# A change to a kernel

A Trainium2 kernel in Tile. Each change is traced through the code before it is run; then its result is given, and at the end why.

## The inputs

From the reference program:

~~~python
kernel_name = 'mk_adj_resnorm_d4_adj_128_351ec7'
~~~

The reference program's inputs, by name, type and shape:

~~~text
x: float32 [4096, 128]
adj: float32 [4096, 4096]
L0_gnn_W: float32 [128, 128]
L0_gnn_a: float32 [256, 1]
L1_gnn_W0: float32 [3, 128, 256]
L1_gnn_b0: float32 [256]
L1_gnn_W1: float32 [3, 256, 128]
L1_gnn_b1: float32 [128]
L2_gnn_weight: float32 [128, 128]
L2_gnn_att_src: float32 [1, 4, 32]
L2_gnn_att_dst: float32 [1, 4, 32]
L2_gnn_bias: float32 [128]
L3_gnn_W_self: float32 [128, 128]
L3_gnn_W_neigh: float32 [128, 128]
~~~

## The kernel

This version passes the check below. Parts that the changes do not touch are left out, as marked.

~~~python
from collections import deque
from contextlib import ExitStack
import numpy as np
import concourse.bass as bass
import concourse.tile as tile
from concourse import mybir
from concourse.masks import make_identity
from concourse._compat import with_exitstack
F32 = mybir.dt.float32
BF16 = mybir.dt.bfloat16
I32 = mybir.dt.int32
U16 = mybir.dt.uint16
# ... lines 13 to 17 left out
P = 128
IB = 512
TB = IB // P
# ... lines 21 to 26 left out
NEAR = 6
QT = 3
SLOTS = QT * P
MOST = 24
REST = MOST - NEAR
PAIRED = [0, 1, 2]
LAST = [0, 1]
# ... lines 34 to 37 left out
def adj_resnorm_d4(ctx: ExitStack, tc: tile.TileContext, x_in, xT_in, adj, adjT, pairs, diag_in, w0g, w0gT, a0, w1a, b1a,
                   w1b, b1b, w2, w2T, att_src, att_dst, b2, w3s, w3n, out):
    nc = tc.nc
    N, F = x_in.shape
    NT = N // P
# ... lines 43 to 49 left out
    state = ctx.enter_context(tc.tile_pool(name="state", bufs=1))
# ... lines 51 to 77 left out
    def later_inputs():
        for t, src in ((B1A, b1a), (B1B, b1b), (W2, w2), (ATS, att_src.rearrange("o h f -> (h f) o")),
                       (ATD, att_dst.rearrange("o h f -> (h f) o")), (B2R, b2.to_broadcast([P, F])), (W2S[:, 0:F], w2T),
                       (W3[:, 0, :], w3n), (W3[:, 1, :], w3s)):
            tc.keep_in_program_order(nc.sync.dma_start(t, src))
    def later_constants(psum, name):
        with tc.tile_pool(name="setup", bufs=1) as pool:
            att = pool.tile([P, 2, H], F32, name="att")
            nc.vector.memset(att, 0.0)
            for h in range(H):
                hp = slice(h * FO, (h + 1) * FO)
                for s, v in enumerate((ATS, ATD)):
                    tc.keep_in_program_order(nc.vector.tensor_copy(att[hp, s, h:h + 1], v[hp, :]))
# ... lines 91 to 96 left out
            rows = pool.tile([96, H], F32, name="rows")
            nc.vector.tensor_reduce(rows, ident[0:96, :].rearrange("p (q c) -> p c q", q=4)[:, 0:H, 0:3], AX.X, ALU.add)
            nc.vector.tensor_copy(selD, rows[:, :, None].to_broadcast([96, H, P]))
            tc.keep_in_program_order(nc.vector.tensor_tensor(W3[:, 1, :], W3[:, 1, :], ident, ALU.add))
# ... lines 101 to 112 left out
    def chunk(pool, src, ib, c, name="chunk", pinned=False):
        t = pool.tile([P, TB, IB], F32, name=name)
        r = nc.sync.dma_start(t, src[ib, c])
        if pinned:
            tc.keep_in_program_order(r)
# ... lines 118 to 233 left out
    def layer0(ld, ps_acc, ps_tr, ps_mm):
        with tc.tile_pool(name="l0", bufs=1) as l0, tc.tile_pool(name="l0w", bufs=2) as l0w, \
                tc.tile_pool(name="l0k", bufs=3) as l0k, \
                tc.tile_pool(name="ps_den", bufs=2, space=PSUM) as ps_den:
# ... lines 238 to 261 left out
            def masks(a, pinned=False):
                pos = l0w.tile([P, TB, IB], BF16, name="pos", bufs=5)
                r = nc.vector.tensor_scalar(pos, a, 0.0, None, op0=ALU.is_gt)
                if pinned:
                    tc.keep_in_program_order(r)
# ... lines 267 to 296 left out
            takes = deque()
            def first_list(i, a):
                top, at = firsts
                rows = a
                if i < NB - 1:
                    while takes:
                        takes.popleft()()
                    rows = x[:, i % 2 * (NT // 2):(i % 2 + 1) * (NT // 2), :].rearrange("p (k t) f -> p k (t f)", k=TB)
                    nc.scalar.copy(rows, a)
                def take(k):
                    row = rows[:, k, :]
# ... lines 308 to 311 left out
                    nc.vector.max_index(at[:, k, i, :], top[:, k, i, :], row)
                for k in range(TB):
                    takes.append(lambda k=k: take(k))
                if i == NB - 1:
                    while takes:
                        takes.popleft()()
# ... lines 318 to 321 left out
            def in_order(r):
                if ordered:
                    if ordered[-1] is not None:
# ... lines 325 to 360 left out
            def scores(i, pe):
# ... lines 362 to 364 left out
                sums = columns(parts)
                nc.vector.tensor_copy(e[:, tb], sums[:, :, 0])
                nc.vector.tensor_copy(den[:, tb], sums[:, :, 1])
                nc.vector.tensor_copy(degrees[0][:, tb], sums[:, :, 2])
# ... lines 369 to 376 left out
            for i in range(2):
# ... lines 378 to 380 left out
                known = []
                for n, j in enumerate(order):
# ... lines 383 to 398 left out
                    elif takes and i and n > 1:
                        takes.popleft()()
# ... lines 401 to 403 left out
                    if j <= i and p is None and n > 0:
                        p = ps_acc.tile([P, IB], F32, name="pacc")
                    if j < i:
                        known.append((j, a))
                    while n > 0 and known:
                        j, a = known.pop(0)
# ... lines 410 to 414 left out
            def sums_of(i, j, pe, first, last, pool=ld, name="chunk"):
# ... lines 416 to 421 left out
                elif takes:
                    takes.popleft()()
# ... lines 424 to 427 left out
            for i in range(2, NB):
# ... lines 429 to 437 left out
                def sums(group, first=False):
                    got = []
                    for n, j in enumerate(group):
# ... lines 441 to 444 left out
                        else:
                            got.append(sums_of(i, j, pe, first and n == 0, j == i and i in (2, NB - 1)))
                        if i == 2 and first:
                            keep_busy(lambda k: got[-1][2][:, k, :], TB)
                    if first and len(waiting) == 2:
                        keep(*waiting[1], rest[2], True)
                    return got
                def products(got, before=0):
                    for n, (j, a, _) in enumerate(got):
# ... lines 454 to 461 left out
                products(sums(groups[0], True), 1)
                second = sums(groups[1])
# ... lines 464 to 469 left out
                for n, group in enumerate(groups[2:], 3):
                    got = sums(group)
                    products(got)
                    if n == len(groups):
                        above_product(*owed[-1], kept[owed[-1]])
                        rest = (i, p, pe, got[-1][1], got[-1][2])
# ... lines 476 to 478 left out
                if i == 7:
                    tc.keep_in_program_order(nc.sync.dma_start(x, x_in.rearrange("(t p) f -> p t f", p=P)))
# ... lines 481 to 484 left out
            def finish(i):
                tb = slice(i * TB, (i + 1) * TB)
                nc.vector.tensor_add(den[:, tb], columns(edges[:, i * IB:(i + 1) * IB])[:, :, 1], den[:, tb])
                z = small.tile([P, TB], F32, name="z")
                nc.vector.tensor_scalar_max(z, den[:, tb], 1e-27)
                nc.vector.reciprocal(z, z)
                nc.vector.scalar_tensor_tensor(z, den[:, tb], 0.0, z, op0=ALU.is_gt, op1=ALU.mult)
                q = transpose4(ps_tr, "ptr", lambda k: numT[:, (i * TB + k) * P:(i * TB + k + 1) * P], in_order)
                for k in range(TB):
                    t = i * TB + k
                    nc.vector.scalar_tensor_tensor(x[:, t, :], q[:, k, :], z[:, k:k + 1], x[:, t, :],
                                                   op0=ALU.mult, op1=ALU.add)
                    stats(x[:, t, :], t)
            again = [(i, j) for i in range(NB - 3) for j in range(i + 3, NB)]
            finished, todo, ends = [], [], []
            rows = {}
            def step(after=0):
                if len(ends) > after:
                    i = ends.pop(0)
                    if i is not None:
                        normalize_x(i, ps_tr, "ptr", in_order)
                if todo:
                    finished.append(todo.pop(0))
                    finish(finished[-1])
# ... lines 509 to 511 left out
            for g in range(0, len(again), 2):
                got = []
                for i, j in again[g:g + 2]:
                    a = chunk(ld, adjT, i, j)
                    if j == i + 3:
                        rows[i] = (ps_mm.tile([P, IB], F32, name="pmm") if i == 1 else ps_den.tile([P, IB], F32, name="pden")), None
                    edge_sums(rows[i][0], masks(a), j, xp, j == i + 3, j == NB - 1)
                    got.append((i, j, a))
# ... lines 520 to 524 left out
                for n, (i, j, a) in enumerate(got):
# ... lines 526 to 528 left out
                    if j == i + 3:
                        rows[i] = rows[i][0], ps_acc.tile([P, IB], F32, name="pacc")
                    product(rows[i][1], j, a, j == i + 3, j == NB - 1)
                    if j == 3:
                        scores(NB - 1, rest[2])
                    if j == NB - 1:
                        add(i, rows[i][1], rows[i][0])
# ... lines 536 to 544 left out
            while todo or ends:
# ... lines 546 to 560 left out
    def network(usual):
        with ExitStack() as whole:
            enter = lambda **kw: whole.enter_context(tc.tile_pool(reuse_waits="tile", **kw))
            with ExitStack() as first, ExitStack() as l1h_pool:
                ps_acc, ps_tr, ps_mm = [first.enter_context(tc.tile_pool(name=n, bufs=2, space=PSUM, reuse_waits="tile"))
# ... lines 566 to 619 left out
                pairs = {c: lists.pairs(c) for c in PAIRED} if usual else {}
                def fetch(c, n):
                    for _ in range(n):
                        next(pairs[c], None)
                made = lists.build(0) if usual else None
                done = []
                def beside_first(ib, n, c, a):
                    if 0 < c < FAR[0] or ib in LAST and c in FAR:
                        lists.take(ib, c, a)
                    if (len(done), n) in ((1, 0), (1, 4), (2, 0)):
                        next(made)
                    if len(done) > 2 and n == 3:
                        tc.keep_in_program_order(lists.pause(t1[:, done[-1] * TB, 0:1]))
                        fetch(0, TB * 9 // 4)
                for ib, blk, p in propagate(lambda jt: x[:, jt, :], finished, seen=beside_first, blocks=[2, 3, 0, 4, 5, 1, 6, 7]):
# ... lines 635 to 637 left out
                    done.append(ib)
                    if usual:
                        lists.store(2, ib, t1)
                v = state.tile([P, NT, F], F32, name="v")
                def t2_of(t2T, p, cols):
                    return nc.vector.scalar_tensor_tensor(t2T, p, 2.0, xT[:, cols], op0=ALU.mult, op1=ALU.subtract)
                def second_end(ib, t2T):
                    blk = slice(ib * IB, (ib + 1) * IB)
                    for hh in range(HH):
                        ph = ps_mm.tile([P, IB], F32, name="pmm")
                        for k, r in enumerate((xT[:, blk], t1T[:, blk], t2T)):
                            nc.tensor.matmul(ph, W1A[:, k, hh * P:(hh + 1) * P], r, start=k == 0, stop=k == 2)
                        elu(hT[:, hh, blk], ph, B1A[:, hh:hh + 1], B1N[:, hh:hh + 1])
                    q = ps_tr.tile([P, TB, F], F32, name="ptr")
                    for k in range(TB):
                        for hh in range(HH):
# ... lines 654 to 661 stand in the diff
                    t2T = l1w.tile([P, IB], F32, name="t2T")
                    r = t2_of(t2T, p, blk)
                    if usual:
                        lists.chained(r)
                    second_end(ib, t2T)
                t1_pool.close()
                w = state.tile([P, NT, F], F32, name="w", tag="yn")
# ... lines 669 to 675 stand in the diff
                def times_w1(p, ib):
                    for hh in range(HH):
                        nc.tensor.matmul(p, W1B[:, HH + hh, :], hT[:, hh, ib * IB:(ib + 1) * IB], start=False, stop=False)
                for ib, blk, p in propagate(lambda jt: v[:, jt, :], beside=times_w1, seen=third, blocks=[b for b in range(NB) if not usual or b not in PAIRED]):
                    lvT = l1w.tile([P, IB], F32, name="t2T")
                    nc.scalar.copy(lvT, p)
                    q = transpose4(ps_tr, "ptr", lambda k: lvT[:, k * P:(k + 1) * P])
# ... lines 683 to 688 stand in the diff
                        nc.tensor.matmul(ph, wd[:, hh, :], hT[:, hh, blk], start=hh == 0, stop=hh == HH - 1)
                    nc.scalar.copy(h0T[:, blk], ph)
            if usual:
                sparse_layers(enter, lists, w, h0T)
                return
            factors = enter(name="factors", bufs=1)
            rdeg = factors.tile([P, NT], F32, name="rdeg")
            es = factors.tile([P, NT, H], F32, name="es")
            cs = factors.tile([P, NT, H], F32, name="cs")
            deg = factors.tile([P, NT, NW + 1], F32, name="deg")
            ps_nd = enter(name="ps_nd", bufs=1, space=PSUM)
            ps_a = [enter(name="ps_a", bufs=1, space=PSUM)]
            ps_p = enter(name="ps_p", bufs=1, space=PSUM)
# ... lines 702 to 707 left out
            def block_end(ib, p):
# ... lines 709 to 743 left out
                for half in range(2):
# ... lines 745 to 755 left out
                    for pn, at in zip(pns, range(half + 1 - len(pns), half + 1)):
                        two = slice(ib * TB + 2 * at, ib * TB + 2 * at + 2)
                        nc.scalar.activation(cs[:, two, :], pn[:, :, F:F + H], AF.Exp, scale=0.2)
                        nc.scalar.activation(es[:, two, :], pn[:, :, F:F + H], AF.Exp, scale=0.8)
                        for k in range(2):
                            t = ib * TB + 2 * at + k
# ... lines 762 to 784 left out
            class Pass:
                def __init__(self, blocks, heads):
# ... lines 787 to 790 left out
                    self.D, self.made = None, 0
                    self.sums = ps_nd
# ... lines 793 to 813 left out
                def targets(self, parts=range(4)):
                    if self.D is None:
                        self.D = l2w.tile([P, 4, IB], F32, name="D", bufs=2)
                    size = 2 if self is passes[2] else 1
                    for some in (parts[i:i + size] for i in range(0, len(parts), size)):
                        ds = []
                        for q, (pool, name) in zip(some, ((ps_x, "px"), (ps_p, "pp"))):
# ... lines 821 to 824 left out
                        for q, d in zip(some, ds):
                            nc.scalar.copy(self.D[:, q, :], d)
                            self.made += 1
                def step(self, nt, a, ap):
                    assert self.made == 4
# ... lines 830 to 837 left out
                    if self.wide:
                        t, t2 = flat(tau), flat(tau2)
                        only = self is passes[1] and layer1_done
# ... lines 841 to 850 left out
                def product(self, is_den, nt, r):
                    if nt == 0 and is_den:
                        self.den = self.sums.tile([P, IB], F32, name="den")
                    elif nt == 0:
                        self.num = self.sums.tile([P, IB], F32, name="num")
                    acc = self.den if is_den else self.num
                    for q, (head, _) in enumerate(self.parts):
                        nc.tensor.matmul(acc[32 * q:32 * q + 32, :], weights(nt, head, is_den), r[:, q, :],
                                         start=nt == 0, stop=nt == NT - 1)
                    if nt == NT - 1:
                        if is_den:
                            self.nd = (acc3[:, 0:WB].rearrange("p (q i) -> p q i", q=2) if self is passes[1]
                                       else l2w.tile([P, 2, IB], F32, name="nd"))
                        nc.scalar.copy(self.nd[:, int(is_den), :], acc)
                def finish(self):
                    more = (ps_p, "pp") if self in passes[0:2] else (ps_nd, "den") if self is passes[-1] else None
                    turn = lambda pool, name, i: transpose4(pool, name, lambda k: self.nd[:, i, k * P:(k + 1) * P])
                    if self in passes[2:-1]:
                        yield
                    q = turn(ps_x, "px", 1)
                    if more:
                        qn = turn(*more, 0)
                    yield
                    rd = small.tile([P, TB, 4], F32, name="rd")
                    nc.vector.reciprocal(rd, q.rearrange("p k (g f) -> p k g f", f=FO)[:, :, :, 0])
                    if not more:
                        qn = turn(ps_x, "px", 0)
                        yield
                    z = l2w.tile([P, TB, 4, FO], F32, name="z")
                    nc.vector.tensor_mul(z.rearrange("p k q f -> p (k q) f"), qn.rearrange("p k (g f) -> p (k g) f", f=FO),
                                         rd.rearrange("p k g -> p (k g)")[:, :, None].to_broadcast([P, TB * 4, FO]))
                    n, f = len(self.blocks), slice(self.heads[0] * FO, (self.heads[-1] + 1) * FO)
                    for i, b in enumerate(self.blocks):
                        xb = x[:, b * TB:(b + 1) * TB, f].rearrange("p k (h f) -> p k h f", f=FO)
                        eng = nc.vector if self is passes[-1] else nc.gpsimd
                        eng.tensor_tensor(xb, z.rearrange("p k (h b) f -> p k h b f", b=n)[:, :, :, i, :], xb, ALU.add)
                    yield
# ... lines 888 to 923 left out
            def layer3_product(blocks):
                first, last = blocks[0] == 0, blocks[-1] == NB - 1
                done = None
                for ib in range(NB):
                    parts = 2 if last and ib == NB - 1 else 1
                    n = IB // parts
                    for lo in range(0, IB, n):
# ... lines 931 to 933 left out
                        for c in blocks:
                            if lo == 0:
                                a = chunk(ld, adjT, ib, c)
                            for k in range(TB):
# ... lines 938 to 940 left out
                                if done and k == 1:
                                    layer3_out(done)
                                    done = None
# ... lines 944 to 948 left out
                        if last:
                            done = range((ib * IB + lo) // P, (ib * IB + lo + n) // P)
                        yield True
                if done:
                    layer3_out(done)
# ... lines 954 to 976 left out
            with tc.manual_schedule(engines={mybir.EngineType.PE, mybir.EngineType.DVE, mybir.EngineType.Activation,
                                             mybir.EngineType.Pool}):
                chains = deque()
                pieces = deque()
                behind = deque()
# ... lines 982 to 985 left out
                passes[0].sums = ps_first
                todo = deque((p, nt) for nt in range(NT) for p in passes[0:2])
                todo += [(p, nt) for p in passes[2:] for nt in range(NT)]
                ahead = None
                def one(queue):
                    while queue:
                        r = next(queue[0], None)
                        if r is not None or queue[0].gi_frame is not None:
                            return r
                        queue.popleft()
# ... lines 996 to 1000 left out
                def load():
                    nonlocal ahead
                    if todo and todo[0][0] is not passes[1]:
                        ahead = todo[0][0].load(todo[0][1])
                def step():
                    this, nt = todo.popleft()
# ... lines 1007 to 1009 left out
                    if nt == NT - 1 and this is passes[0]:
                        chains.append(passes[2].targets())
                def num(this, nt, tau2):
                    this.product(False, nt, tau2)
                    if nt == NT - 1 and this is not passes[-1]:
                        if this is passes[0]:
                            first_sums.close()
                            ps_a.append(enter(name="ps_a2", bufs=1, space=PSUM))
                        chains.append(this.finish())
                        if this.heads[-1] == H - 1:
                            chains.append(layer3_blocks(this.blocks))
                            chains.append(start_product(this.blocks))
                            if this is passes[1]:
# ... lines 1023 to 1026 left out
                def products():
                    if len(behind) > 2:
                        this, nt, _, tau2 = behind.popleft()
                        num(this, nt, tau2)
                    this, nt, tau, tau2 = behind.popleft()
                    this.product(True, nt, tau)
                    num(this, nt, tau2)
                    this, nt, tau, _ = behind[0]
                    this.product(True, nt, tau)
                for ib in range(NB):
# ... lines 1037 to 1039 left out
                    for first, last in zip(cuts, cuts[1:]):
# ... lines 1041 to 1052 left out
                        if last == NB:
                            end = block_end(ib, p)
                            next(end)
# ... lines 1056 to 1064 left out
                credit = 0.0
                wait = False
                while todo:
# ... lines 1068 to 1073 left out
                    if todo[0] == (passes[1], NT - 1):
                        while passes[2].made < 4:
# ... lines 1076 to 1088 left out
                    credit = min(credit + (2.0 if todo and todo[0][0].wide else 3.4), 6.0) if pieces else 0.0
                    while credit >= 1.0 and pieces and not wait:
                        credit -= 1.0
                        wait = one(pieces)
                this, nt, _, tau2 = behind.popleft()
# ... lines 1094 to 1097 left out
                for chain in (this.finish(), layer3_blocks(this.blocks)):
                    for _ in chain:
                        one(pieces)
                while pieces:
                    one(pieces)
            for _ in layer3_product(this.blocks):
# ... lines 1104 to 1108 left out
            call = getattr(self.engine, name)
            return lambda *a, **kw: self.pin(call(*a, **kw))
    class Lists:
        def __init__(self, whole, first, layer, own_entries):
            enter = lambda **kw: whole.enter_context(tc.tile_pool(reuse_waits="tile", **kw))
            self.keep = keep = enter(name="lists", bufs=1)
            self.psum = first.enter_context(tc.tile_pool(name="ps_u", bufs=2, space=PSUM, reuse_waits="tile"))
            dram = enter(name="dram", bufs=1, space=bass.MemoryType.DRAM)
            self.table = dram.tile([N + 1, F + H], F32, name="table")
            self.table_early = dram.tile([N + 1, F + H], F32, name="table_early")
            self.tables = [dram.tile([N + 1, F], F32, name=f"rows{n}") for n in range(3)]
            self.spread = dram.tile([NB, P, TB * SLOTS], BF16, name="spread")
            self.top = state.tile([P, NT, NB, 8], F32, name="top", tag="dv")
# ... lines 1122 to 1127 stand in the diff
            self.where = keep.tile([P, NT, QT], I32, name="where")
            units = len(PAIRED) * TB
            self.back = keep.tile([P, units, NEAR + QT], F32, name="back")
            self.into = keep.tile([P, units, QT], F32, name="into_column")
            self.column = keep.tile([P, TB], I32, name="column")
            self.tile_column = keep.tile([P, TB, QT], I32, name="tile_column")
            self.bad = keep.tile([P, 4, NB], F32, name="bad")
            self.iota = keep.tile([P, P], F32, name="iota")
            self.slot = keep.tile([P, SLOTS], F16, name="slot")
            self.place = keep.tile([P, TB, QT], F32, name="place")
            self.first = keep.tile([P, NB, 8], F32, name="first")
            self.own = keep.tile([P, 1], F32, name="own")
            self.below = keep.tile([P, P], BF16, name="below")
            self.row = keep.tile([P, TB, QT], I32, name="row")
            flat = lambda t: t.rearrange("p s r -> p (s r)") if len(t.shape) > 2 else t
            with tc.tile_pool(name="lists_i", bufs=1) as pool:
# ... lines 1144 to 1161 left out
                for rows in self.tables:
                    nc.scalar.dma_start(rows[N:N + 1, :], zero)
# ... lines 1164 to 1168 left out
            self.work = layer.enter_context(tc.tile_pool(name="lists_w", bufs=1, reuse_waits="tile"))
            self.both_at = self.work.tile([P, units, NEAR + QT], I32, name="both_at")
            self.both = self.work.tile([P, units, NEAR + QT, 2], F32, name="both_ways")
        def chained(self, r):
            if self.last is not None:
# ... lines 1174 to 1177 left out
        def take(self, ib, c, a, pinned=False):
            pin = self.chained if pinned else lambda r: r
            for k in range(TB):
# ... lines 1181 to 1188 left out
                pin(nc.vector.max_index(self.at[:, t - TB, ib, :], self.top[:, t, ib, :], row))
# ... lines 1190 to 1193 left out
        def build(self, c, pinned=False):
            pin = tc.keep_in_program_order if pinned else lambda r: r
# ... lines 1196 to 1198 left out
            top, found_at = (self.top[:, ts], self.at[:, (c - 1) * TB:c * TB]) if c else firsts
            flat = lambda t: t.rearrange("p k s r -> p (k s r)")
            rows = lambda t: t.rearrange("p k s r -> p k (s r)")
# ... lines 1202 to 1209 left out
            vector.tensor_reduce(deg, rows(there), AX.X, ALU.add)
# ... lines 1211 to 1214 left out
            vector.tensor_tensor(rows(key), rows(key), self.first.rearrange("p s r -> p (s r)")[:, None, :].to_broadcast([P, TB, NB * 8]), ALU.add)
            vector.tensor_mul(flat(key), flat(key), flat(there))
            pairs = top.rearrange("p k s r -> p (k s) r")
            vector.tensor_reduce(self.bad[:, 0, c:c + 1], pairs[:, :, 7], AX.X, ALU.max)
            vector.tensor_tensor(twice, pairs[:, :, 0:7], pairs[:, :, 1:8], ALU.is_equal)
            vector.tensor_mul(twice, twice, pairs[:, :, 1:8])
            vector.tensor_reduce(self.bad[:, 1, c:c + 1], twice, AX.XY, ALU.max)
            for k in range(TB):
                row, left = rows(key)[:, k], rows(there)[:, k]
# ... lines 1224 to 1241 left out
            at = work.tile([P, TB, SLOTS], BF16, name="spread")
            for k in range(TB):
                vector.tensor_scalar(at[:, k], self.slot, base[:, k:k + 1], None, op0=ALU.is_ge)
                vector.scalar_tensor_tensor(at[:, k], self.slot, end[:, k:k + 1], at[:, k], op0=ALU.is_lt, op1=ALU.mult)
            nc.scalar.dma_start(self.spread[c], at.rearrange("p k s -> p (k s)"))
            vector.tensor_reduce(self.bad[:, 3, c:c + 1], end, AX.X, ALU.max)
            for k in range(TB if c not in PAIRED else 0):
                same = work.tile([P, NEAR, NB * 8], F32, name="same", bufs=1)
                vector.tensor_tensor(same, best[:, k, 0:NEAR][:, :, None].to_broadcast([P, NEAR, NB * 8]),
                                        rows(key)[:, k][:, None, :].to_broadcast([P, NEAR, NB * 8]), ALU.is_equal)
                vector.tensor_tensor(same, same, rows(top)[:, k][:, None, :].to_broadcast([P, NEAR, NB * 8]), ALU.mult)
# ... lines 1253 to 1256 left out
            for k in range(TB):
                for j in range(QT):
                    pin(nc.tensor.matmul(u[:, k, j, :], at[:, k, j * P:(j + 1) * P], rec[:, k, :], start=True, stop=True))
# ... lines 1260 to 1274 left out
            if c in PAIRED:
                n = PAIRED.index(c)
                us = slice(n * TB, (n + 1) * TB)
                at = self.both_at[:, us]
                vector.tensor_copy(one(self.into[:, us]), u[:, :, 2 * REST])
                vector.tensor_scalar(at, self.source[:, ts], N - 1, 9, op0=ALU.bitwise_and, op1=ALU.logical_shift_left)
# ... lines 1281 to 1283 left out
                vector.tensor_tensor(at[:, :, 0:QT], at[:, :, 0:QT], own, ALU.bitwise_or)
                vector.tensor_tensor(at[:, :, QT:], at[:, :, QT:], self.column[:, :, None].to_broadcast([P, TB, NEAR]), ALU.bitwise_or)
                vector.tensor_scalar(at, at, n << 21, None, op0=ALU.bitwise_or)
                yield
                return
            where = self.where[:, ts]
            high = work.tile([P, TB, QT], I32, name="high", bufs=1)
            source = work.tile([P, TB, QT], I32, name="from", bufs=1)
            vector.tensor_copy(source, self.source[:, ts, 0:QT])
            vector.tensor_copy(one(where), u[:, :, 2 * REST])
            vector.tensor_scalar(where, where, 11, c << 18, op0=ALU.logical_shift_left, op1=ALU.bitwise_or)
            vector.tensor_scalar(high, source, 7 << 9, 12, op0=ALU.bitwise_and, op1=ALU.logical_shift_left)
            vector.tensor_tensor(where, where, high, ALU.bitwise_or)
            vector.tensor_scalar(high, source, IB - 1, None, op0=ALU.bitwise_and)
            vector.tensor_tensor(where, where, high, ALU.bitwise_or)
            vector.tensor_tensor(where, where, self.row, ALU.bitwise_or)
# ... lines 1300 to 1306 stand in the diff
                for j in range(QT):
                    yield self.by_index(self.value[:, t, j:j + 1], flat, self.where[:, t, j:j + 1])
        def pairs(self, c):
            flat = pairs.rearrange("c s i e -> (c s i) e")
            n = PAIRED.index(c)
            for u in range(n * TB, (n + 1) * TB):
                for j in range(NEAR + QT):
                    yield self.by_index(self.both[:, u, j, :], flat, self.both_at[:, u, j:j + 1])
        def paired(self, c):
            n = PAIRED.index(c)
            us, ts = slice(n * TB, (n + 1) * TB), slice(c * TB, (c + 1) * TB)
            key = self.work.tile([P, TB, NEAR + QT], F32, name="number")
            pin = self.chained
            pin(nc.vector.tensor_copy(key, self.source[:, ts]))
            pin(nc.vector.tensor_copy(self.value[:, ts], self.both[:, us, :, 0]))
            pin(nc.vector.scalar_tensor_tensor(self.back[:, us], key, float(N), self.both[:, us, :, 1], op0=ALU.is_lt, op1=ALU.mult))
        def rows_of(self, u, out, n):
            t = tile_of(u)
            for j in range(NEAR + QT):
                yield self.by_index(out[:, j, 0:F], self.tables[n], self.source[:, t, j:j + 1])
        def weigh(self, u, own, got, here, hot, pinned=False):
# ... lines 1328 to 1333 left out
            for j in range(QT, QT + NEAR):
                pin(nc.vector.scalar_tensor_tensor(here, got[:, j, 0:F], self.back[:, u, j:j + 1], here, op0=ALU.mult, op1=ALU.add))
        def store(self, n, ib, v):
            nc.scalar.dma_start(self.tables[n][ib * IB:(ib + 1) * IB, :].rearrange("(k p) f -> p k f", p=P), v[:, ib * TB:(ib + 1) * TB, :])
        def pause(self, behind=None):
            of = self.idle[:, 0:1] if behind is None else behind
            return nc.gpsimd.tensor_tensor(self.idle[:, 0:1], of, self.idle[:, 1:2], ALU.mult)
        def check(self, psum, name):
# ... lines 1342 to 1347 left out
            units = len(PAIRED) * TB
            free = self.into.rearrange("p u j -> p (u j)")
            left, own = free[:, 0:units], free[:, units:2 * units]
            nc.vector.tensor_scalar(self.back, self.back, 0.0, None, op0=ALU.is_gt)
            nc.vector.tensor_reduce(left, self.back, AX.X, ALU.add)
            for n, c in enumerate(PAIRED):
# ... lines 1354 to 1369 left out
    def tile_of(u):
        return PAIRED[u // TB] * TB + u % TB
    def second_product(lists, pool, pairs, t1, t1T, xT, hT, v, done, t2_of, second_end):
        units = len(LAST) * TB
        E = NEAR + QT
        late = slice(5 * IB, 8 * IB)
        soon = slice(2 * IB, 5 * IB)
        places = [t[:, cols].rearrange("p (j f) -> p j f", f=F)
                  for t, cols in ((hT[:, 0], late), (hT[:, 1], late), (t1T, soon), (xT, soon))]
        got = places[0:2] * 2 + places[2:4] * 2
        made, sums = {}, {}
        plan = {}
        def at(h, f, *args):
            plan.setdefault(h, []).append(lambda: f(*args))
# ... lines 1384 to 1392 stand in the diff
        def product(u):
            t, k = tile_of(u), u % TB
            if k == 0:
                sums[0] = pool.tile([P, IB], F32, name="t2T")
            p = lists.psum.tile([P, P], F32, name="u")
            nc.tensor.matmul(p, made.pop(u), ident, start=True, stop=False)
# ... lines 1399 to 1422 stand in the diff
            hooks[0] += 1
            if c in FAR:
# ... lines 1425 to 1442 stand in the diff
            made[u] = here, hot
        def product(u):
            t = tile_of(u)
            here, hot = made.pop(u)
            g = got.pop(u)
            p = ps_tr.tile([P, F], F32, name="ptr")
            for j in range(QT):
                nc.tensor.matmul(p, hot[:, j, :], g[:, j, :], start=j == 0, stop=False)
# ... lines 1451 to 1457 stand in the diff
                lists.store(1, c, w)
                ph = ps_mm.tile([P, IB], F32, name="pmm")
                for hh in range(hT.shape[1]):
                    nc.tensor.matmul(ph, wd[:, hh, :], hT[:, hh, blk], start=hh == 0, stop=hh == hT.shape[1] - 1)
                nc.scalar.copy(h0T[:, blk], ph)
        def builds():
            for c in (3, 4, 5, 6, 7):
# ... lines 1465 to 1477 stand in the diff
            hooks[0] += 1
            if h < 5 or h % 2:
# ... lines 1480 to 1485 stand in the diff
    def sparse_layers(enter, lists, w, h0T):
        psum, ps_p, ps_x = [enter(name=n, bufs=b, space=PSUM) for n, b in (("ps_u", 2), ("ps_p", 4), ("ps_x", 2))]
        l2 = enter(name="l2", bufs=2)
        spread, table = lists.spread, lists.table
        lists.psum = psum
        E = NEAR + QT
        W = 3 * H + 1
        ld = ld_of[0]
        rows = state.tile([P, NT, F + H], F32, name="rows", tag="v")
        own = l2.tile([P, NT, F + H], F32, name="own", bufs=1)
        dst = l2.tile([P, NT, W], BF16, name="dst", bufs=1)
        near = l2.tile([P, NT, H], F32, name="near", bufs=1)
# ... lines 1498 to 1505 left out
        fresh = None
        stored = set()
        packed = state.tile([P, EARLY - 2, QT, F + H], F32, name="packed", tag="dv")
        def early():
            for t in range(EARLY):
                if t < 2:
                    got[t] = l2.tile([P, E, F + H], F32, name="got", bufs=4)
                for j in range(QT):
                    lists.by_index(got[t][:, j, :] if t < 2 else packed[:, t - 2, j, :], lists.table_early, lists.source[:, t, j:j + 1])
        def block_end(ib, p):
# ... lines 1516 to 1527 left out
            nonlocal fresh
            fresh = oT[:, 0:1]
# ... lines 1530 to 1544 left out
            for half in range(2):
# ... lines 1546 to 1553 left out
                nc.vector.tensor_tensor(rows[:, two, :], pn[:, :, 0:F + H], scale.to_broadcast([P, 2, F + H]), ALU.mult)
                nc.vector.tensor_tensor(near[:, two, :], pn[:, :, F + H:F + 2 * H], scale.to_broadcast([P, 2, H]), ALU.mult)
                fresh = rows[:, two.start, 0:1]
            for of in (lists.table_early, table) if ib < NB - 1 else (table,):
                nc.scalar.dma_start(of[ib * IB:(ib + 1) * IB, :].rearrange("(k p) f -> p k f", p=P), rows[:, tb, :])
# ... lines 1559 to 1561 left out
            nc.vector.tensor_tensor(e, near[:, tb, :], rows[:, tb, F:F + H], ALU.add)
# ... lines 1563 to 1574 left out
            nc.vector.tensor_tensor(heads(own[:, tb, 0:F]), heads(rows[:, tb, 0:F]), e[:, :, :, None].to_broadcast([P, TB, H, FO]), ALU.mult)
# ... lines 1576 to 1581 left out
        got, told, wide = {}, {}, {}
        def gathers(t, behind={}):
            if t >= NT:
                return
            if t not in got:
                got[t] = l2.tile([P, E, F + H], F32, name="got", bufs=4)
            if 2 <= t < EARLY:
                nc.scalar.copy(got[t][:, 0:QT, :], packed[:, t - 2])
            for j in range(QT if t < EARLY else 0, E):
                nc.gpsimd.indirect_dma_start(got[t][:, j, :], None, table,
                                             bass.IndirectOffsetOnAxis(ap=lists.source[:, t, j:j + 1], axis=0))
                if j % 2:
                    lists.pause(behind.get(j))
# ... lines 1595 to 1598 left out
        def targets(t):
            if t < NT:
                at = wide[t // TB][:, t % TB]
                told[t] = psum.tile([P, QT * W + E * H + F + H], F32, name="u")
                for j in range(QT):
                    nc.tensor.matmul(told[t][:, j * W:(j + 1) * W], at[:, j * P:(j + 1) * P], dst[:, t], start=True, stop=True)
        def edges(t):
            g, u = got.pop(t), told.pop(t)
            d = u[:, 0:QT * W].rearrange("p (j s) -> p j s", s=W)
            wt = u[:, QT * W:QT * W + E * H].rearrange("p (j h) -> p j h", h=H)
            a = lists.value[:, t][:, :, None].to_broadcast([P, E, H])
            gw = l2.tile([P, E + 1, F + H], F32, name="gw")
            nc.scalar.copy(gw[:, E, :], own[:, t, :])
# ... lines 1612 to 1614 left out
            e = l2.tile([P, E, H], F32, name="score")
# ... lines 1616 to 1620 left out
            nc.vector.tensor_tensor(gw[:, 0:E, F:F + H], e, a, ALU.mult)
            nc.vector.tensor_tensor(wt, gw[:, 0:E, F:F + H], a, ALU.mult)
            nc.vector.tensor_tensor(heads(gw[:, 0:E, 0:F]), heads(g[:, :, 0:F]), wt[:, :, :, None].to_broadcast([P, E, H, FO]), ALU.mult)
            here = l2.tile([P, F + H], F32, name="here")
            nc.vector.tensor_reduce(here, gw[:, QT:, :].rearrange("p j f -> p f j"), AX.X, ALU.add)
            return u[:, QT * W + E * H:], into, gw, here
        def sums(so, into, gw, here):
# ... lines 1628 to 1668 left out
        adds = deque()
        ahead = {}
        def columns(t0, n, ib, queue=nc.sync):
# ... lines 1672 to 1674 left out
            queue.dma_start(a, src)
            return a
        def layer3_product(t0, n):
            for ib in range(NB):
                if ib % (TB // n) == 0:
                    a = ahead.pop((t0, ib), None)
                    if a is None:
# ... lines 1682 to 1688 left out
        def add_up():
            while adds:
                t0, p, blk = adds.popleft()
# ... lines 1692 to 1697 left out
        def layer3_end(t0, n, ib, a):
# ... lines 1699 to 1701 left out
            for k in range(TB):
                at = slice(ib * IB + k * P, ib * IB + (k + 1) * P)
                nc.tensor.matmul(p[:, k, :], acc3[:, at], ident, start=True, stop=False)
# ... lines 1705 to 1731 left out
        with tc.manual_schedule(engines={mybir.EngineType.PE, mybir.EngineType.DVE, mybir.EngineType.Activation,
                                         mybir.EngineType.Pool}):
            chains, pieces = deque(), deque()
            def one(queue, n=1):
                while queue and n:
                    r = next(queue[0], queue)
                    if r is not queue:
                        n -= 1
                    else:
                        queue.popleft()
            def multiply(n):
                for _ in range(n):
# ... lines 1744 to 1748 left out
            others = deque()
            pulled, weighed, apart = {}, {}, {}
            def pull():
                for u in range(len(LAST) * TB):
                    pulled[u] = l2.tile([P, E, F + H], F32, name="got", bufs=4)
                    yield from lists.rows_of(u, pulled[u], 1)
                for c in (5, 6, 7):
                    yield from lists.values(c)
# ... lines 1757 to 1761 left out
            def product(u):
                c, k = PAIRED[u // TB], u % TB
                if k == 0:
                    apart[c] = ps_p.tile([P, IB], F32, name="pp")
                p = apart[c][:, k * P:(k + 1) * P]
                here, into = weighed.pop(u)
                g = pulled.pop(u)
                nc.tensor.matmul(p, here[:, 0:F], ident, start=True, stop=False)
                for j in range(QT):
                    nc.tensor.matmul(p, g[:, j, 0:F], into[:, j, :], start=False, stop=j == QT - 1)
                if k == TB - 1:
                    end = block_end(c, apart.pop(c))
                    next(end)
                    others.append(end)
            plan = {}
# ... lines 1777 to 1782 stand in the diff
            order = [0, 1, 3, 4, 5, 6, 2, 7]
            hook = 0
            for ib in range(NB):
                if ib in LAST:
                    continue
                p = ps_p.tile([P, IB], F32, name="pp")
                for n, c in enumerate(order):
                    a = chunk(ld, adjT, ib, c)
                    for k in range(TB):
                        nc.tensor.matmul(p, w[:, c * TB + k, :], a[:, k, :], start=n == 0 and k == 0,
                                         stop=n == NB - 1 and k == TB - 1)
                        if k == 1:
                            one(others)
                    for _ in range(2 if ib == NB - 1 else 1):
                        one(chains)
                    for f in plan.pop(hook, ()):
                        f()
                    if known is not None:
                        lists.pause(known)
                    for _ in range(3):
                        next(pulls, None)
                    known = fresh
                    hook += 1
                end = block_end(ib, p)
                next(end)
                chains.append(end)
            assert not plan and not others
            while NB - 2 not in stored:
                one(chains)
            deque(pulls, 0)
            early()
            while chains:
# ... lines 1815 to 1824 left out
            for t in range(NT):
# ... lines 1826 to 1832 left out
                made = edges(t)
# ... lines 1834 to 1837 left out
                so = sums(*made)
# ... lines 1839 to 1843 left out
                for _ in range(3):
# ... lines 1845 to 1847 left out
                if summed is not None:
                    behind[5] = summed
                gathers(t + 2, behind)
            while chains or pieces:
# ... lines 1852 to 1855 left out
            ends = deque()
            late = [columns(NT - 1, 1, ib) for ib in range(0, NB, TB)]
            for ib in range(NB + 1):
                if ib < NB:
                    ends.append(layer3_end(NT - 1, 1, ib, late[ib // TB][:, ib % TB]))
                    next(ends[-1])
                if ib:
                    next(ends.popleft(), None)
                if ib < NB:
                    next(ends[-1])
# ... lines 1866 to 1868 left out
def kernel(x, adj, L0_gnn_W, L0_gnn_a, L1_gnn_W0, L1_gnn_b0, L1_gnn_W1, L1_gnn_b1, L2_gnn_weight,
           L2_gnn_att_src, L2_gnn_att_dst, L2_gnn_bias, L3_gnn_W_self, L3_gnn_W_neigh):
    import concourse.bacc as bacc
    from concourse.bass_utils import run_bass_kernel_spmd
    x, adj = np.asarray(x), np.asarray(adj)
    def blocks(v, rows, cols):
        return v.reshape(v.shape[0] // rows, rows // P, P, v.shape[1] // cols, cols).transpose(3, 0, 2, 1, 4)
    column_blocks = lambda v: np.asarray(v).reshape(-1, P).T
    host = {
        "x": x, "xT": x.T, "adj": blocks(adj, 2 * P, 2 * IB), "adjT": blocks(adj.T, IB, IB),
        "pairs": np.stack([np.stack([adj[:, c * IB:(c + 1) * IB], adj[c * IB:(c + 1) * IB].T], axis=-1) for c in PAIRED]),
# ... lines 1880 to 1887 left out
    for name, value in host.items():
        v = np.ascontiguousarray(value)
        arrays[f"in_{name}"] = v
        args.append(nc.dram_tensor(f"in_{name}", v.shape, mybir.dt.from_np(v.dtype), kind="ExternalInput").ap())
    args.append(nc.dram_tensor("out_0", x.shape, mybir.dt.from_np(x.dtype), kind="ExternalOutput").ap())
# ... lines 1893 to 1896 left out
~~~

## The check

Each version is built for the chip and then run in the instruction-level simulator with its race detector on. The run must end, and the outputs must be finite and agree with the reference within bounds. A version can fail by a data race, a semaphore race, a deadlock, NaN or inf, wrong values, a read of memory that it has not written, or a refusal by the build. The simulator fills memory that was never written with NaN and refuses most reads of bytes that still belong to an earlier tile. Tile gives a tile its slot at its first write; tiles of one tag take their slots in the order in which the code first writes them, while other ready work may be reordered; a deadlock over slots is found when the kernel is built. The race detector takes semaphore waits and drains, with what follows from them, as order. Queue order serves between TensorE's matmuls and transposes, except in the row-tile case below; on another engine it does not order a compute instruction's write after an earlier compute instruction's read, whatever the distance. It also counts as data races, when nothing orders them, two engines on one PSUM bank and 32-partition quadrant, reads included; two matmuls from different row tiles of one tiling mode into one bank and quadrant; and two Pool instructions in which different Q7 cores both read or both write the same 16 partitions, the cores being counted from each operand's start partition. A wait on an engine's compute instruction covers its earlier compute instructions. Most reads of SBUF or PSUM bytes last written under another tensor's name are refused, padding included.

## Change 1, to the kernel above

~~~diff
--- before.py
+++ after.py
@@ -654,8 +654,8 @@
                             nc.tensor.matmul(q[:, k, :], hT[:, hh, (ib * TB + k) * P:(ib * TB + k + 1) * P],
                                              w2x[:, hh, :], start=hh == 0, stop=hh == HH - 1)
                     nc.scalar.copy(v[:, ib * TB:(ib + 1) * TB, :], q)
-                    done[-1] = ib
                     if usual:
+                        lists.fresh = v[:, ib * TB, 0:1]
                         lists.store(0, ib, v)
                 second = second_product(lists, l1w, pairs, t1, t1T, xT, hT, v, done, t2_of, second_end) if usual else None
                 for ib, blk, p in propagate(lambda jt: t1[:, jt, :], order=[0, 4, 1, 5, 2, 6, 3, 7], seen=second, blocks=[b for b in range(NB) if not usual or b not in LAST]):
@@ -669,7 +669,7 @@
                 h0T = xT
                 third = None
                 if usual:
-                    fetch(PAIRED[-1], TB * 9)
+                    lists.finish()
                     lists.paired(PAIRED[-1])
                     l1s = l1h_pool.enter_context(tc.tile_pool(name="l1s", bufs=2, reuse_waits="tile"))
                     third = third_product(lists, l1s, ps_tr, ps_mm, v, w, hT, W1B, wd, h0T)
@@ -683,6 +683,7 @@
                     r = nc.vector.tensor_copy(w[:, ib * TB:(ib + 1) * TB, :], q)
                     if usual:
                         lists.chained(r)
+                        lists.fresh = w[:, ib * TB, 0:1]
                         lists.store(1, ib, w)
                     ph = ps_mm.tile([P, IB], F32, name="pmm")
                     for hh in range(HH):
@@ -1122,6 +1123,8 @@
             self.at = keep.tile([P, NT - TB, NB, 8], U16, name="at")
             self.diag = own_entries
             self.last = None
+            self.fresh = None
+            self.queue, self.credit = deque(), 0.0
             nc.scalar.dma_start(self.diag, diag_in)
             self.source = keep.tile([P, NT, NEAR + QT], I32, name="source")
             self.value = keep.tile([P, NT, NEAR + QT], F32, name="value")
@@ -1300,7 +1303,21 @@
             yield
         def by_index(self, out, of, index):
             tc.keep_in_program_order(nc.gpsimd.indirect_dma_start(out, None, of, bass.IndirectOffsetOnAxis(ap=index, axis=0)))
-            tc.keep_in_program_order(self.pause())
+            tc.keep_in_program_order(self.pause(self.fresh))
+        def ask(self, hook, rows):
+            self.queue.append((hook, rows))
+            return rows
+        def feed(self, hook, rate):
+            self.credit += rate
+            while self.credit >= 1 and self.queue and self.queue[0][0] <= hook:
+                if next(self.queue[0][1], self) is self:
+                    self.queue.popleft()
+                else:
+                    self.credit -= 1
+            self.credit = min(self.credit, rate)
+        def finish(self, rows=None):
+            while self.queue and any(rows is None or r is rows for _, r in self.queue):
+                deque(self.queue.popleft()[1], 0)
         def values(self, c):
             flat = adjT.rearrange("a b p k i -> (a b p k i)")[:, None]
             for t in range(c * TB, (c + 1) * TB):
@@ -1384,9 +1401,14 @@
         def fetch(c, n):
             for _ in range(n):
                 next(pairs[c], None)
-        def pull(u):
-            deque(lists.rows_of(u, got[u], 2), 0)
+        rows = [lists.rows_of(u, got[u], 2) for u in range(units)]
+        def some(c, n):
+            for _ in range(n):
+                if next(pairs[c], pairs) is pairs:
+                    return
+                yield
         def weigh(u):
+            lists.finish(rows[u])
             here = pool.tile([P, F], F32, name="here2", bufs=1)
             lists.weigh(u, t1[:, tile_of(u), :], got[u], here, got[u][:, E:E + QT, :], True)
             made[u] = here
@@ -1399,24 +1421,27 @@
             for j in range(QT):
                 nc.tensor.matmul(p, got[u][:, j, :], got[u][:, E + j, :], start=False, stop=j == QT - 1)
             t2_of(sums[0][:, k * P:(k + 1) * P], p, slice(t * P, (t + 1) * P))
+            lists.fresh = sums[0][:, k * P:k * P + 1]
             if k == TB - 1:
                 second_end(PAIRED[u // TB], sums.pop(0))
         for c, h in ((1, 0), (2, 14)):
             build = lists.build(c, True)
             for n in range(3):
                 at(h + 3 * n, next, build)
-        at(0, pull, 0)
-        at(0, pull, 1)
-        at(7, fetch, 1, TB * E)
+        def known(c):
+            lists.finish(asked[c])
+            lists.paired(c)
+        asked = {}
+        for h, what in ((2, 0), (2, 1), (7, (1, TB * E)), (12, 2), (14, 3), (25, 4), (25, 5), (26, (2, 12)), (35, 6), (37, 7), (45, (2, TB * E))):
+            if isinstance(what, int):
+                lists.ask(h, rows[what])
+            else:
+                asked[what[0]] = lists.ask(h, some(*what))
         at(8, lists.paired, 0)
-        at(26, lists.paired, 1)
+        at(26, known, 1)
         for u, h in enumerate((9, 11, 27, 30, 33, 35, 41, 44)):
             at(h, weigh, u)
             at(h + 1, product, u)
-        for u, h in ((2, 12), (3, 13), (4, 25), (5, 25), (6, 35), (7, 37)):
-            at(h, pull, u)
-        at(26, fetch, 2, 12)
-        at(45, fetch, 2, TB * E)
         hooks = [0]
         def seen(ib, n, c, a):
             h = hooks[0]
@@ -1425,18 +1450,22 @@
                 lists.take(ib, c, a, True)
             for f in plan.pop(h, ()):
                 f()
+            lists.feed(h, 3.4)
             if h == 47:
                 assert not plan and not made and not sums
         return seen
     def third_product(lists, pool, ps_tr, ps_mm, v, w, hT, W1B, wd, h0T):
         units = len(PAIRED) * TB
         E = NEAR + QT
-        got, made = {}, {}
+        got, made, asked = {}, {}, {}
         def pull(u):
+            def rows():
+                got[u] = pool.tile([P, E, F], F32, name="got3", bufs=3)
+                yield from lists.rows_of(u, got[u], 0)
             if u < units:
-                got[u] = pool.tile([P, E, F], F32, name="got3", bufs=3)
-                deque(lists.rows_of(u, got[u], 0), 0)
+                asked[u] = lists.ask(3, rows())
         def weigh(u):
+            lists.finish(asked[u])
             here = pool.tile([P, F], F32, name="here3")
             hot = pool.tile([P, QT, P], F32, name="hot3")
             lists.weigh(u, v[:, tile_of(u), :], got[u], here, hot, True)
@@ -1451,7 +1480,8 @@
             for hh in range(hT.shape[1]):
                 nc.tensor.matmul(p, hT[:, hh, t * P:(t + 1) * P], W1B[:, hT.shape[1] + hh, :], start=False, stop=hh == hT.shape[1] - 1)
             nc.vector.tensor_tensor(w[:, t, :], p, here, ALU.add)
-            pull(u + 2)
+            lists.fresh = w[:, t, 0:1]
+            pull(u + 3)
             if u % TB == TB - 1:
                 c = PAIRED[u // TB]
                 blk = slice(c * IB, (c + 1) * IB)
@@ -1465,13 +1495,13 @@
                 for _ in lists.build(c, True):
                     yield
         build = builds()
-        pull(0)
-        pull(1)
+        for u in range(3):
+            pull(u)
         plan = {}
         for u, h in enumerate((6, 9, 11, 14, 16, 19, 22, 24, 27, 30, 32, 35)):
             plan.setdefault(h, []).append(lambda u=u: weigh(u))
             plan.setdefault(h + 1, []).append(lambda u=u: product(u))
-        plan[36].append(lambda: (deque(lists.values(3), 0), deque(lists.values(4), 0)))
+        plan[34] = [lambda: (lists.ask(34, lists.values(3)), lists.ask(34, lists.values(4)))]
         hooks = [0]
         def seen(ib, n, c, a):
             h = hooks[0]
@@ -1480,6 +1510,7 @@
                 next(build, None)
             for f in plan.pop(h, ()):
                 f()
+            lists.feed(h, 3.5)
             if h == 39:
                 assert not plan and next(build, None) is None
         return seen
@@ -1777,6 +1808,8 @@
             for u, h in enumerate((7, 10, 13, 16, 19, 22, 25, 28)):
                 plan.setdefault(h, []).append(lambda u=u: weigh(u))
                 plan.setdefault(h + 1, []).append(lambda u=u: product(u))
+            lists.finish()
+            lists.fresh = None
             pulls = pull()
             known = None
             load_spread(0)
~~~

### Trace

1. Hunks in order.
- Network end of pass 2: `done[-1] = ib` goes and `lists.fresh = v[:, ib * TB, 0:1]` comes.
- Before pass 3: `lists.finish()` replaces `fetch(PAIRED[-1], TB * 9)`.
- Pass 3 block end: `lists.fresh = w[...]`.
- `Lists`: `fresh`, `queue`, `credit`.
- `by_index` pauses on `self.fresh`; `ask`, `feed` and `finish` are new.
- `second_product`: gathers become generators, queued at hooks 2, 2, 7, 12, 14, 25, 25, 26, 35, 37, 45. `known(1)` runs at 26 and the feed rate is 3.4.
- `third_product`: tag `got3` is made lazily, three gathers are ahead instead of two, values(3) and values(4) are queued at 34, rate 3.5.
- Sparse part: `finish()`, then `fresh = None`.

2. New Pool operand. `pause(behind)` issues `nc.gpsimd.tensor_tensor(self.idle[:, 0:1], of, self.idle[:, 1:2], ALU.mult)`. `of` is now a [P,1] fp32 column of v, w or t2T. Are these in SBUF? v and w are state tiles and t2T comes from `l1w`; the Trainium skill's GPSIMD page forbids only PSUM. Every operand starts at partition 0, so core k keeps partitions 16k to 16k+15, and no two cores touch the same ones.

3. Is each `fresh` column written before its first read? v: `nc.scalar.copy(v[:, ib * TB:...], q)` stands just above the assignment. t2T: `t2_of(sums[0][:, k*P:(k+1)*P], ...)` stands above `sums[0][:, k * P:k * P + 1]`. w in a block: `tensor_copy(w[...])` precedes it. w in a unit: `tensor_tensor(w[:, t, :], p, here, ALU.add)` precedes it. Before any of them `fresh` is None and `pause` takes `idle`. Each is the same name as its writer, and Tile gives the cross-engine wait.

4. Could a stale t2T column be read after its slot turned over? Products 0 to 3 run at hooks 10, 12, 28, 31, and the tile from product 0 lives until the `second_end` of product 3. Reads of its columns follow product 0 at 10 and stop when a block end sets `fresh` to v after hook 15; they resume after 28 and stop at 31, because `second_end` itself sets `fresh = v[...]` after the product's assignment. The second tile (34, 36, 42, 45) behaves alike, and its last `second_end` leaves v. So no Pool read falls outside the tile's former lifetime, and no slot wait is lengthened past a later first write.

5. Places in pass 2. Places 0 and 1 are `hT[:, 0]` and `hT[:, 1]`, columns 2560 to 4095, 12 x 128: 9 gathered and 3 hot. rows[2] is gated at 12 and product(0), the last reader of that place, is at 10. rows[3] is gated at 14, product(1) at 12. rows[4] and rows[5] go into t1T and xT columns of blocks 2 to 4 at 25, the former hook; block 4 is the third block and its hooks end at 23. rows[6] at 35 follows product(4) at 34, and rows[7] at 37 follows product(5) at 36. At a hook the plan runs before `feed`, so the reads come first. hT block 5 is written after hook 31, where product(3) has already been issued.

6. Does `finish(rows[u])` leap over a gate? It pops from the head until rows[u] has gone. Queue hooks are nondecreasing, so everything ahead has a hook no later than that of rows[u]: 2, 2, 12, 14, 25, 25, 35, 37 against weigh hooks 9, 11, 27, 30, 33, 35, 41, 44. No early gather results. If rows[u] has already left, `any` is false and nothing is drained.

7. Counts. Hooks 0 and 1 leave credit 3.4; hook 2 brings 6.8, 6 gathers, rest 0.8. rows[0] and rows[1] need 18 and end near hook 6; some(1, 36) ends near 18; rows[2] and rows[3] near 23. pairs(0) was drawn 5 x 9 = 45 times in pass 1, at least the 36 needed, so `paired(0)` at 8 stands. `known(1)` at 26 finishes asked[1], all 36. For c = 2, 12 come from the first item; the second gives the other 24 and stops on exhaustion. About 10 to 13 go by hook 47 and `lists.finish()` drains the remainder before `paired(PAIRED[-1])`. asked[2] is overwritten, but only asked[1] is looked up.

8. Pass 3. `got[u]` is set inside the generator; `weigh(u)` first calls `lists.finish(asked[u])`, so it exists. Three bufs: u = 0, 1, 2 fill them, and `pull(u + 3)` comes after `got.pop(u)` and the matmuls of product(u). For u = 3, asked at hook 7, the slot of 0 has its last reader already in the program; the last trip, u = 11, is asked at product(8), hook 28, and weighed at 35. With 9 bounded by `if u < units`, indices end at 11. Could a Pool gather wait on something behind itself? It waits on product u and on `fresh`, both earlier in program order, so no cycle. Table 0 is fully stored, since every pass 2 `second_end` precedes this pass.

9. `plan[34] = [...]` could overwrite an entry. Weigh hooks are 6, 9, 11, 14, 16, 19, 22, 24, 27, 30, 32, 35 and products are one later, up to 33 and 36; 34 is free. values(3) and values(4) read `self.where`, which build(3) and build(4) write. Calls to `build` through hook 34 are 5 + 15 = 20. The assertion at 39 needs all five builds done within 23 calls; at an equal number of steps, at most 4 each, the first two take 8 calls, done by hook 9. Some of the build lines are left out, so the exact count is not printed.

10. The 24 value gathers follow the row gathers, which `finish(asked[11])` completes by 35. About 17 more fit by hook 39, and the rest go at `lists.finish()` in the sparse part, before `edges` reads `lists.value`. `where` and `value` are in the `keep` pool, still open. `fresh` is then w, still live as the matmul operand. Afterwards `fresh = None`, so `early()` and `pull()` pause on `idle` as before. Lines 1498 to 1505 are left out and nothing is claimed of them.

11. Removed `done[-1] = ib`: in the printed lines `done[-1]` is read only in `beside_first`, during pass 1, before any `second_end`. The new `seen` does not read it.

12. Weighing. No printed access lacks a writer, a slot or a count. The riskiest new access is the Pool read of a rotating t2T column; it closes by `second_end(...)` resetting `fresh` to v before the tile is given up. Next is the third gather ahead in `got3`, closed by `bufs=3` with `pull(u + 3)` behind product(u). The forecast is a pass, with residual risk in scheduling and unseen lines.

Verdict before the run: it passes the check (chance of passing: 85 in 100).

### Result

The version passed the check. It also gave the right result on a Trainium2 chip.

## Why change 1 passed

A near version read memory that it had not written, or went out of bounds:

~~~text
RuntimeError: Attempt to read data for sbuf tensor both_ways_2293 (id: 362) accessed memory that's potentially conflicting with
  - i_2259 (line 1147, id: 356)
~~~

From that version to this one:

~~~diff
--- before.py
+++ after.py
@@ -1405,8 +1405,7 @@
         def some(c, n):
             for _ in range(n):
-                r = next(pairs[c], None)
-                if r is None:
+                if next(pairs[c], pairs) is pairs:
                     return
-                yield r
+                yield
         def weigh(u):
             lists.finish(rows[u])
~~~

The easiest place to break is how `some` decides that a gather generator has ended. `pairs` does `yield self.by_index(...)`, and `by_index` has no return, so every live step hands back None. The passing line is `if next(pairs[c], pairs) is pairs: return`: its default is an object that no step yields, so only exhaustion stops it. `feed` does the same with `self` as default.

The near version had `r = next(pairs[c], None)` and `if r is None: return`. The first draw issued one gather, returned None and ended the item. For c = 1 that leaves 35 of the 36 columns of `both` for units 4 to 7 unwritten, since `beside_first` fetches only from pairs(0). At hook 26 `known(1)` finds nothing left to finish and `lists.paired(1)` reads `self.both[:, us, :, 0]` and `[..., 1]`. The message names `both_ways_2293` and an older owner, `i_2259`. The reader is likely a copy in `paired(1)`, as the message does not name it. Block 2 would get two gathers of 36 (not run).

The rule comes from Python in the code: a default for `next` that is tested to tell that the generator has ended must differ from every yielded value. The refusal of bytes under an older name is the check's.

The trace in hindsight. Steps 7 and 8 carried the forecast, but step 7's "stops on exhaustion" never tested what `next` returns against the sentinel, the real risk.

Step 7: "ends near 18" is false: at 3.4 per hook the 36 gathers end at hook 16; rows[2] and rows[3] end at 22, which "near 23" allows.

Step 9: "The assertion at 39 needs all five builds done" is false: `builds` yields None, so `next(build, None) is None` also holds for a live generator.

Step 10: "About 17 more fit by hook 39" is false: the rows end at hook 32, then 7+3+4+3+4+3 = 24, all of them.

Step 9 rested partly on left-out build lines; step 10 left lines 1498 to 1505 open. The result settles both for this version.

To carry over. When a change paces issue by drawing from generators, check what each step yields against the default given to `next`; if the steps yield None, a None default that is tested for the end ends the item after one gather and its readers can meet unwritten bytes.
